# A change to a kernel

A Trainium2 kernel in raw Bass. Each change is traced through the code before it is run; then its result is given, and at the end why.

## The inputs

The reference program's inputs, by name, type and shape:

~~~text
x: float32 [2, 2048, 512]
ctx_1024: float32 [2, 77, 512]
L0_attn_W_in: float32 [1552, 512]
L0_attn_conv_w: float32 [1536, 4]
L0_attn_conv_b: float32 [1536]
L0_attn_A_param: float32 [16]
L0_attn_dt_bias: float32 [16]
L0_attn_W_out: float32 [512, 512]
L0_xattn_q_w: float32 [512, 512]
L0_xattn_q_b: float32 [512]
L0_xattn_k_w: float32 [512, 512]
L0_xattn_k_b: float32 [512]
L0_xattn_v_w: float32 [512, 512]
L0_xattn_v_b: float32 [512]
L0_xattn_o_w: float32 [512, 512]
L0_xattn_o_b: float32 [512]
L0_ffn_slot_query: float32 [1, 16, 512]
L0_ffn_d_Wq: float32 [512, 512]
L0_ffn_d_Wk: float32 [512, 512]
L0_ffn_d_Wv: float32 [512, 512]
L0_ffn_d_Wo: float32 [512, 512]
L0_ffn_d_bq: float32 [512]
L0_ffn_d_bk: float32 [512]
L0_ffn_d_bv: float32 [512]
L0_ffn_d_bo: float32 [512]
L0_ffn_c_Wq: float32 [512, 512]
L0_ffn_c_Wk: float32 [512, 512]
L0_ffn_c_Wv: float32 [512, 512]
L0_ffn_c_Wo: float32 [512, 512]
L0_ffn_c_bq: float32 [512]
L0_ffn_c_bk: float32 [512]
L0_ffn_c_bv: float32 [512]
L0_ffn_c_bo: float32 [512]
L0_ffn_e_ln_g: float32 [16, 512]
L0_ffn_e_ln_b: float32 [16, 512]
L0_ffn_e_W1: float32 [16, 512, 2048]
L0_ffn_e_b1: float32 [16, 2048]
L0_ffn_e_Wg: float32 [16, 512, 2048]
L0_ffn_e_bg: float32 [16, 2048]
L0_ffn_e_W2: float32 [16, 2048, 512]
L0_ffn_e_b2: float32 [16, 512]
~~~

## The kernel

This version passes the check below. Parts that the changes do not touch are left out, as marked.

~~~python
from contextlib import ExitStack
import concourse.bass as bass
import concourse.mybir as mybir
F32 = mybir.dt.float32
ALU = mybir.AluOpType
ACT = mybir.ActivationFunctionType
AX = mybir.AxisListType
P = 128
BATCH, SEQ, D = 2, 2048, 512
TOKENS = BATCH * SEQ
TILES = TOKENS // P
CHUNKS = SEQ // P
KC = D // P
HEADS = 16
HD = D // HEADS
HG = P // HD
GROUPS = HEADS // HG
TAPS = 4
HALO = TAPS - 1
CONV = 3 * D
CT = CONV // P
CTX = 77
SLOTS = 16
SROWS = HEADS * SLOTS
SM = SROWS // P
EXPERTS = 16
F = 2048
# ... lines 28 to 30 left out
UNIT = 4096
UNITS = 6
FQ = F // 4
def broadcast(ap, shape):
    return ap.broadcast_to(shape)
BT = 2 * P
BLOCKS = SEQ // BT
PAIRS = ((8, 9), (10, 11), (0, 1), (2, 3), (4, 5), (6, 7))
NP = len(PAIRS)
NX = 2
NCB = NP - NX
PROJ_W = HALO + BT
# ... lines 43 to 47 left out
PROJ1_AT = CONV1_AT - CT * PROJ_W
class Stage:
    def __init__(self, nc, tag, arena=None, room=0):
        self.nc, self.tag, self.stack, self.arena, self.room, self.used, self.taken = nc, tag, ExitStack(), arena, room, 0, []
# ... lines 52 to 58 left out
    def sb(self, name, shape):
# ... lines 60 to 66 left out
        return self.stack.enter_context(self.nc.sbuf_tensor(f"{self.tag}_{name}", shape, F32))
    def banks(self, n=8):
        return [self.stack.enter_context(self.nc.psum_tensor(f"{self.tag}_bank{i}", [P, 512], F32)) for i in range(n)]
# ... lines 70 to 84 left out
    for dst, src in ((hold["win"], io["WinT"][:, 0:CONV].rearrange("(k p) n -> p k n", p=P)), (hold["taps"], io["conv_w"]),
                     (hold["convb"], io["conv_b"]), (hold["wout"], io["WoutT"].rearrange("(k p) n -> p k n", p=P))):
# ... lines 87 to 102 left out
            last = nc.tensor.matmul(bank[:, i * BT:(i + 1) * BT], hold["win"][:, k, m * P:(m + 1) * P],
                                    hold["xT"][b % 2][:, k, :], start=(k == 0), stop=(k == KC - 1))
    last.then_inc(s["proj_done"], 1)
def take_pair(nc, act, hold, q, bank):
    s, b, taps, convb = hold["mix"], q // NP, hold["taps"], hold["convb"]
    m0 = PAIRS[q % NP][0]
    proj, conv = hold["proj"][b % 2], hold["conv"][b % 2]
# ... lines 110 to 118 left out
        last = nc.scalar.activation(conv[:, m0 + i, :], bank[:, i * BT:(i + 1) * BT], ACT.Identity, bias=convb[:, m0 + i:m0 + i + 1], scale=taps[:, m0 + i, HALO:TAPS])
# ... lines 120 to 122 left out
def weigh_taps(nc, act, hold, q):
    s, b, taps = hold["mix"], q // NP, hold["taps"]
# ... lines 125 to 134 left out
def add_taps(nc, pool, hold, q):
    s, b = hold["mix"], q // NP
    m0, n = PAIRS[q % NP][0], x_pairs(q)
    conv, product = hold["conv"][b % 2][:, m0:m0 + 2, :], hold["product"][(n - 1) % 2]
    pool.wait_ge(s["proj_out"], q + 1)
    pool.wait_ge(s["prod_done"], n)
    for k in range(HALO):
        if k:
            pool.wait_ge(s["convX_step"], 2 * (n - 1) + k)
        last = nc.gpsimd.tensor_tensor(conv, conv, product[:, k, :, :], ALU.add)
        last.then_inc(s["convX_step"] if k < HALO - 1 else s["convX"], 1)
def convolve(nc, dve, hold, q):
    s, b, taps = hold["mix"], q // NP, hold["taps"]
    m0, n = PAIRS[q % NP][0], cb_pairs(q)
    proj, conv = hold["proj"][b % 2], hold["conv"][b % 2]
# ... lines 150 to 160 left out
def tables_stage(nc, io, hold):
    with Stage(nc, "tab", hold["arena"], PROJ0_AT) as st:
# ... lines 163 to 177 left out
        norm = st.sb("norm", [P, BATCH, CHUNKS, HEADS])
# ... lines 179 to 194 left out
        bank = st.banks()
        PROJ, RATES = bank[6:8], bank[5]
# ... lines 197 to 209 left out
        with nc.Block() as block:
            @block.sync
            def _(sp):
# ... lines 213 to 242 left out
            def _(pool):
# ... lines 244 to 264 left out
            def _(pe):
# ... lines 266 to 293 left out
                        last = nc.tensor.transpose(bank[6 + b][:, sub * P:(sub + 1) * P], arow[:, b, sub * P:(sub + 1) * P], hold["ident"][:])
                    last.then_inc(s["a_turned"], 1)
                def project(q):
                    project_pair(nc, pe, hold, q, PROJ[q % 2])
# ... lines 298 to 324 left out
                        last = nc.tensor.transpose(RATES[:, (2 * b + i) * P:(2 * b + i + 1) * P], rate[:, b, i * 8:(i + 1) * 8, :], hold["ident"][:])
# ... lines 326 to 341 left out
            def _(act):
# ... lines 343 to 378 left out
            def _(dve):
# ... lines 380 to 405 left out
                running_sums(dve, bank[0][:], carry2, cume, CHUNKS, bank[1][:]).then_inc(s["norm_steps"], 1)
                dve.wait_ge(s["exp_ready"], 2)
                dve.wait_ge(s["norm_steps"], 1)
                nc.vector.tensor_tensor(norm[:], pos[:], cume[:], ALU.mult).then_inc(s["norm_steps"], 1)
                dve.wait_ge(s["norm_steps"], 2)
                nc.vector.reciprocal(rnorm[:], norm[:]).then_inc(s["norm_steps"], 1)
# ... lines 412 to 427 left out
def norm_factors(nc, dve, sem, first, x, stats):
# ... lines 429 to 432 left out
        last = nc.vector.bn_stats(stats[:, i, 0:6], x[i])
    last.then_inc(sem, 1)
    dve.wait_ge(sem, first + 1)
    nc.vector.memset(var, EPS)
    for i in range(n):
        last = nc.vector.bn_aggr(stats[:, i, 6:8], stats[:, i, 0:6])
    last.then_inc(sem, 1)
    dve.wait_ge(sem, first + 2)
    nc.vector.tensor_tensor(var, var, stats[:, 0:n, 7:8], ALU.add).then_inc(sem, 1)
    dve.wait_ge(sem, first + 3)
    nc.vector.tensor_scalar(y.bitcast(INT), var.bitcast(INT), 1, None, ALU.logical_shift_right).then_inc(sem, 1)
    dve.wait_ge(sem, first + 4)
    nc.vector.tensor_scalar(y.bitcast(INT), y.bitcast(INT), -1.0, float(MAGIC), ALU.mult, ALU.add).then_inc(sem, 1)
    for i in range(3):
        dve.wait_ge(sem, first + 5 + 3 * i)
        nc.vector.tensor_tensor(t, y, y, ALU.mult).then_inc(sem, 1)
        dve.wait_ge(sem, first + 6 + 3 * i)
        nc.vector.scalar_tensor_tensor(t, t, -0.5, var, ALU.mult, ALU.mult).then_inc(sem, 1)
        dve.wait_ge(sem, first + 7 + 3 * i)
        last = nc.vector.scalar_tensor_tensor(y, t, 1.5, y, ALU.add, ALU.mult)
        last.then_inc(sem, 1)
    dve.wait_ge(sem, first + LN_STEPS)
COLUMN_STEPS = 11
def norm_column(nc, dve, sem, first, x, stats):
# ... lines 457 to 459 left out
    dve.wait_ge(sem, first + 1)
    nc.vector.memset(var, EPS)
    nc.vector.bn_aggr(stats[:, 0, 6:8], stats[:, 0, 0:6]).then_inc(sem, 1)
    dve.wait_ge(sem, first + 2)
    nc.vector.tensor_scalar(var, var, stats[:, 0, 7:8], None, ALU.add)
    nc.vector.tensor_scalar(half, stats[:, 0, 7:8], EPS, -0.5, ALU.add, ALU.mult).then_inc(sem, 1)
    dve.wait_ge(sem, first + 3)
    nc.vector.tensor_scalar(y.bitcast(INT), var.bitcast(INT), 1, None, ALU.logical_shift_right).then_inc(sem, 1)
    dve.wait_ge(sem, first + 4)
    nc.vector.tensor_scalar(y.bitcast(INT), y.bitcast(INT), -1.0, float(MAGIC), ALU.mult, ALU.add).then_inc(sem, 1)
    for i in range(3):
        dve.wait_ge(sem, first + 5 + 2 * i)
        nc.vector.tensor_scalar(t, y, y, half, ALU.mult, ALU.mult).then_inc(sem, 1)
        dve.wait_ge(sem, first + 6 + 2 * i)
        nc.vector.tensor_scalar(y, t, 1.5, y, ALU.add, ALU.mult).then_inc(sem, 1)
    dve.wait_ge(sem, first + COLUMN_STEPS)
    return nc.vector.tensor_scalar(stats[:, 0, 11:12], stats[:, 0, 6:7], y, -1.0, ALU.mult, ALU.mult)
def layernorm(nc, dve, sem, first, x, stats, out):
    norm_factors(nc, dve, sem, first, x, stats)
# ... lines 479 to 486 stand in the diff
        scores = st.sb("scores", [P, HG, GROUPS, P])
        state = st.sb("state", [P, GROUPS, P])
        rateT = [st.sb(f"rateT{i}", [P, BATCH * GROUPS, P]) for i in range(2)]
        yT = st.sb("yT", [P, BATCH, D])
        xr = [st.sb(f"xr{i}", [P, BATCH, D]) for i in range(2)]
# ... lines 492 to 500 stand in the diff
        x1_v = io["x1"].rearrange("(b n) d -> n b d", b=BATCH)
        rate_v = io["rates"].rearrange("(c h n) t -> c h n t", c=CHUNKS, h=HG)
        LAST = CHUNKS - 1
        LAST_PAIR = BLOCKS * NP - 1
        def load_turned(sp, b):
            sp.wait_ge(s["proj_done"], NP * (b - 1))
            sp.dma_start(hold["xT"][b % 2][:], io["xT"][:, b * BT:(b + 1) * BT].rearrange("(k p) n -> p k n", p=P)).then_inc(xT_in[b % 2], 16)
        def load_rates(sp, c):
            wait_later(sp, s["yT_done"], 2 * (c - 1))
            for h in range(HG):
                sp.dma_start(rateT[c % 2][h * HD:(h + 1) * HD, :, :], broadcast(rate_v[c, h].unsqueeze(0), [HD, BATCH * GROUPS, P])).then_inc(rate_in[c % 2], 16)
        def load_residual(sp, c):
            wait_later(sp, s["res_done"], 2 * (c - 1))
            sp.dma_start(x_in[c % 2], x_v[c * P:(c + 1) * P, :, :]).then_inc(x_arrived[c % 2], 16)
# ... lines 515 to 520 stand in the diff
        def turn(pe, c):
            b, at = c // 2, (c % 2) * P
# ... lines 523 to 531 stand in the diff
                last = nc.tensor.transpose(XTURN[:, g * P:(g + 1) * P], conv[:, 8 + g, at:at + P], hold["ident"][:])
            last.then_inc(s["x_turned"], 1)
        def score(pe, c):
            at, conv = (c % 2) * P, hold["conv"][c // 2 % 2]
            wait_later(pe, s["res_done"], 2 * c)
            for g in range(GROUPS):
                for h in range(HG):
                    r = slice(h * HD, (h + 1) * HD)
                    last = nc.tensor.matmul(SCORE[h][:, g * P:(g + 1) * P], conv[r, 4 + g, at:at + P], conv[r, g, at:at + P], start=True, stop=True)
            last.then_inc(s["scores_done"], 1)
        def add_to_state(pe, c):
            pe.wait_ge(s["btok_done"], c + 1)
            pe.wait_ge(s["xs_done"], c + 1)
            for g in range(GROUPS):
                last = nc.tensor.matmul(STATE[:, g * P:(g + 1) * P], btok[:, g * P:(g + 1) * P], xs[:, g * P:(g + 1) * P], start=True, stop=True)
            last.then_inc(s["state_done"], 1)
# ... lines 548 to 553 stand in the diff
            for g in range(GROUPS):
                for h in range(HG):
                    hh = g * HG + h
                    last = nc.tensor.matmul(Y[h * HD:(h + 1) * HD, g * P:(g + 1) * P], xs[:, hh * HD:(hh + 1) * HD], scores[:, h, g, :],
                                            start=False, stop=True, skip_group_check=True)
            last.then_inc(s["y_done"], 1)
        def project_out(pe, c):
# ... lines 561 to 567 stand in the diff
            wait_later(act, s["state_done"], c)
            nc.scalar.activation(btok[:], BTURN[:], ACT.Copy).then_inc(s["btok_done"], 1)
        def take(act, q):
            if q <= LAST_PAIR:
                take_pair(nc, act, hold, q, PROJ[q % 2])
                if q % NP < NX:
                    weigh_taps(nc, act, hold, q)
        def normalise(act, c):
            u = c % 2
            act.wait_ge(s["stats_done"], c + 1)
            wait_later(act, x1_stored[u], 16 * (c // 2))
            for b in range(BATCH):
                last = nc.scalar.activation(x1[u][:, b, :], xr[u][:, b, :], ACT.Identity, bias=stats[u][:, b, 11:12], scale=stats[u][:, b, 9:10])
            last.then_inc(s["x1_done"], 1)
        def weigh_x(dve, c):
            dve.wait_ge(s["x_turned"], c + 1)
            wait_later(dve, s["y_done"], c)
            nc.vector.tensor_tensor(xs[:].rearrange("p (h d) -> p h d", h=HEADS), XTURN[:].rearrange("p (h d) -> p h d", h=HEADS),
                                    broadcast(hold["decay"][:, c, :].unsqueeze(2), [P, HEADS, HD]), ALU.mult).then_inc(s["xs_done"], 1)
# ... lines 587 to 593 stand in the diff
            dve.wait_ge(s["state_done"], c + 1)
            for h in range(HG):
                r = slice(h * HD, (h + 1) * HD)
                last = nc.vector.tensor_tensor(state[r, :, r], STATE[r, :].rearrange("p (g q) -> p g q", g=GROUPS)[:, :, r], state[r, :, r], ALU.add)
            last.then_inc(s["state_added"], 1)
        def rate_outputs(dve, c):
            dve.wait_ge(s["y_done"], c + 1)
            dve.wait_ge(rate_in[c % 2], 16 * HG * (c // 2 + 1))
            wait_later(dve, s["out_done"], 2 * c)
            for b in range(BATCH):
                nc.vector.tensor_tensor(yT[:, b, :], Y[:], rateT[c % 2][:, b * GROUPS:(b + 1) * GROUPS, :].rearrange("p g t -> p (g t)"), ALU.mult).then_inc(s["yT_done"], 1)
        def residual(dve, c):
            u = c % 2
            dve.wait_ge(x_arrived[u], 16 * (c // 2 + 1))
# ... lines 608 to 694 stand in the diff
    kind, half = unit // 2, unit % 2
    if kind < 2:
        src = (io["e_W1"], io["e_Wg"])[kind].rearrange("e (p k) f -> e p (k f)", p=P)[bass.ds(e, 1), :, half * UNIT:(half + 1) * UNIT]
        sp.dma_start(dst, src.rearrange("o p f -> (o p) f")).then_inc(arrived, 16)
# ... lines 699 to 707 stand in the diff
        x1b = [st.sb(f"x1b{i}", [P, D]) for i in range(2)]
        x1T = st.sb("x1T", [P, KC, P])
# ... lines 710 to 715 left out
        yT = st.sb("yT", [P, KC, P])
        xr = st.sb("xr", [P, D])
# ... lines 718 to 723 left out
        shift = st.sb("shift", [P, SM])
        alpha = st.sb("alpha", [P, SM])
# ... lines 726 to 733 stand in the diff
                    "den_done", "rden_done", "normed", "pr_turned", "prT_done", "av_done", "yT_done", "o_done", "x1b_done",
                    "res_done", "ln_step", "stats_done", "x2_done", "x2_turned", "x2T_done", "slot_sc", "slot_step", "slot_shift", "slot_alpha", "slot_exp", "slot_sum",
                    "slot_turned", "sp_prT_done", "z_done", "z_added")
        x1_in, x2_stored, x2T_stored = st.pair("x1_in"), st.pair("x2_stored"), st.pair("x2T_stored")
        LAST = TILES - 1
        def load(sp, t, u):
            wait_later(sp, s["mix_turned"], t - 1)
            wait_later(sp, s["x1b_done"], t - 1)
            sp.dma_start(x1[u][:], io["x1"][bass.ds(t * P, P), :]).then_inc(x1_in[u], 16)
# ... lines 743 to 745 left out
        def store_x2T(sp, t, u):
            sp.wait_ge(s["x2T_done"], t + 1)
# ... lines 748 to 753 stand in the diff
                last = nc.tensor.transpose(TOK[:, k * P:(k + 1) * P], x1[u][:, k * P:(k + 1) * P], hold["ident"][:])
            last.then_inc(s["mix_turned"], 1)
        def queries(pe, t):
# ... lines 757 to 759 left out
            for g in range(GROUPS):
                for k in range(KC):
                    last = nc.tensor.matmul(AV[:, g * P:(g + 1) * P], wq[:, k, g * P:(g + 1) * P], x1T[:, k, :],
                                            start=(k == 0), stop=(k == KC - 1))
# ... lines 764 to 769 stand in the diff
                    r = slice(h * HD, (h + 1) * HD)
                    last = nc.tensor.matmul(SC[:, h, g * CTX:(g + 1) * CTX], qT[r, g, :], hold["k"][r, b, g, :], start=True, stop=True)
            last.then_inc(s["sc_done"], 1)
# ... lines 773 to 776 left out
                    last = nc.tensor.transpose(SC[0:CTX, g, h * P:(h + 1) * P], pr[:, h * GROUPS + g, :], hold["ident"][:])
                last.then_inc(s["pr_turned"], 1)
        def weigh_values(pe, t, b):
            pe.wait_ge(s["qT_done"], min(t + 2, TILES) if isinstance(t, int) else t + 2)
            for g in range(GROUPS):
                pe.wait_ge(s["prT_done"], GROUPS * t + g + 1)
                for i in range(HG):
                    h, r = g * HG + i, i * HD
                    last = nc.tensor.matmul(AV[r:r + HD, g * P:(g + 1) * P], hold["v"][:, b, h * HD:(h + 1) * HD], prT[:, h, :],
                                            start=True, stop=True)
# ... lines 787 to 792 stand in the diff
            last.then_inc(s["o_done"], 1)
        def turn_x2(pe, t, u):
# ... lines 795 to 797 left out
                last = nc.tensor.transpose(TO[:, k * P:(k + 1) * P], x2[u][:, k * P:(k + 1) * P], hold["ident"][:])
# ... lines 799 to 811 left out
                last = nc.tensor.transpose(SLOT[:, SROWS + m * P:SROWS + (m + 1) * P], sp_pr[:, m, :], hold["ident"][:])
            last.then_inc(s["slot_turned"], 1)
        def weigh_tokens(pe, t, u):
            pe.wait_ge(s["sp_prT_done"], t + 1)
            for m, to in enumerate((TOK, TO)):
                if m == 0:
                    pe.wait_ge(s["x1T_done"], min(t + 4, TILES) if isinstance(t, int) else t + 4)
                else:
                    pe.wait_ge(s["res_done"], min(t + 2, TILES) if isinstance(t, int) else t + 2)
                nc.tensor.matmul(to[:], sp_prT[:, m * P:(m + 1) * P], x2[u][:], start=True, stop=True).then_inc(s["z_done"], 1)
        def take_x1T(act, t):
            act.wait_ge(s["mix_turned"], t + 1)
            wait_later(act, s["q_done"], t)
            nc.scalar.activation(x1T[:].rearrange("p k t -> p (k t)"), TOK[:], ACT.Copy).then_inc(s["x1T_done"], 1)
# ... lines 826 to 828 left out
        def take_x2T(act, t, u, half):
# ... lines 830 to 832 left out
            nc.scalar.activation(x2T[u][:].rearrange("p k t -> p (k t)"), TO[:], ACT.Copy).then_inc(s["x2T_done"], 1)
# ... lines 834 to 843 left out
        def take_probsT(act, t):
            wait_later(act, s["av_done"], t)
            for g in range(GROUPS):
                act.wait_ge(s["pr_turned"], GROUPS * t + g + 1)
                nc.scalar.activation(prT[:, g * HG:(g + 1) * HG, :].rearrange("p h t -> p (h t)"), SC[0:CTX, g, :], ACT.Copy).then_inc(s["prT_done"], 1)
        def scale_rows(act, t, u, half):
# ... lines 850 to 852 left out
            nc.scalar.activation(x2[u][:], xr[:], ACT.Identity, bias=stats[:, 0, 11:12], scale=stats[:, 0, 9:10]).then_inc(s["x2_done"], 1)
        def take_slotsT(act, t):
            act.wait_ge(s["slot_turned"], t + 1)
            wait_later(act, s["z_done"], 2 * t)
            nc.scalar.activation(sp_prT[:], SLOT[:, SROWS:2 * SROWS], ACT.Copy).then_inc(s["sp_prT_done"], 1)
        def take_yT(act, t):
            act.wait_ge(s["av_done"], t + 1)
            wait_later(act, s["o_done"], t)
            nc.scalar.activation(yT[:].rearrange("p k t -> p (k t)"), AV[:], ACT.Copy).then_inc(s["yT_done"], 1)
        def take_scores(dve, t, causal):
            src = scores
            dve.wait_ge(s["sc_done"], t + 1)
            wait_later(dve, s["pr_turned"], HG * t)
            if causal:
                nc.vector.tensor_tensor(probs, src, broadcast(hold["mask"][:].unsqueeze(1).unsqueeze(2), [P, HG, GROUPS, CTX]), ALU.add).then_inc(s["masked"], 1)
                src = probs
                dve.wait_ge(s["masked"], 1 if t == 0 else 2)
            nc.vector.tensor_reduce(top[:].rearrange("p (i h) -> p i h", i=HG), src, AX.X, ALU.max).then_inc(s["top_done"], 1)
# ... lines 871 to 873 left out
        def take_queries(dve, t):
            dve.wait_ge(s["q_done"], t + 1)
            wait_later(dve, s["sc_done"], t)
            nc.vector.tensor_tensor(qT[:], AV[:].rearrange("p (g t) -> p g t", g=GROUPS), broadcast(qbias[:].unsqueeze(2), [P, GROUPS, P]),
                                    ALU.add).then_inc(s["qT_done"], 1)
        def slot_maxima(dve, t, b):
# ... lines 880 to 882 left out
            first = 3 * t
            nc.vector.tensor_reduce(tile_top[:], SLOT[:, 0:SROWS].rearrange("p (m t) -> p m t", m=SM), AX.X, ALU.max).then_inc(s["slot_step"], 1)
            dve.wait_ge(s["slot_step"], first + 1)
            nc.vector.scalar_tensor_tensor(tile_top[:], tile_top[:], SCALE, hold["kbias"][:], ALU.mult, ALU.add).then_inc(s["slot_step"], 1)
            dve.wait_ge(s["slot_step"], first + 2)
            nc.vector.tensor_tensor(new_top[:], st_top, tile_top[:], ALU.max).then_inc(s["slot_step"], 1)
            dve.wait_ge(s["slot_step"], first + 3)
# ... lines 890 to 893 left out
        def denominators(dve, t):
            dve.wait_ge(s["exp_done"], t + 1)
            nc.vector.tensor_reduce(den[:], pr[:], AX.X, ALU.add).then_inc(s["den_done"], 1)
# ... lines 897 to 899 left out
        def slot_sums(dve, t, b):
            st_sum = hold["sum"][:, b, :]
            dve.wait_ge(s["slot_exp"], t + 1)
            nc.vector.tensor_tensor(st_sum, st_sum, alpha[:], ALU.mult).then_inc(s["slot_sum"], 1)
# ... lines 904 to 909 stand in the diff
                nc.vector.scalar_tensor_tensor(z, z, alpha[:, m:m + 1], of[:], ALU.mult, ALU.add).then_inc(s["z_added"], 1)
        def residual(dve, t, u):
            dve.wait_ge(s["o_done"], t + 1)
            dve.wait_ge(s["x1b_done"], t + 1)
            wait_later(dve, s["x2_done"], t)
            nc.vector.tensor_tensor(xr[:], TO[:], x1b[u][:], ALU.add).then_inc(s["res_done"], 1)
        def norm(dve, t):
            dve.wait_ge(s["res_done"], t + 1)
            norm_column(nc, dve, s["ln_step"], COLUMN_STEPS * t, xr[:], stats).then_inc(s["stats_done"], 1)
        def add_bias(pool, t, u, half):
            pool.wait_ge(x1_in[u], 16 * (half + 1))
            wait_later(pool, s["res_done"], t - 1)
            nc.gpsimd.tensor_tensor(x1b[u][:], x1[u][:], ob[:], ALU.add).then_inc(s["x1b_done"], 1)
        def normalise(pool, t):
            pool.wait_ge(s["rden_done"], t + 1)
            nc.gpsimd.tensor_tensor(pr[:], pr[:], broadcast(rden[:].unsqueeze(2), [P, HEADS, CTX]), ALU.mult).then_inc(s["normed"], 1)
        def tiles(eng, body):
# ... lines 927 to 935 left out
            alone(CHUNKS - 2, CHUNKS - 1, CHUNKS, CHUNKS + 1)
            loop(CHUNKS + 2, TILES - 2, 1)
            alone(TILES - 2, TILES - 1)
        def before(t, tiles):
# ... lines 940 to 958 stand in the diff
                        for unit in FIRST_UNITS[t]:
                            prefetch(sp, io, ring, ring_in, 0, unit)
                tiles(sp, step)
                store_x2(sp, LAST, 1)
                store_x2T(sp, LAST, 1)
                for u in range(2):
                    sp.wait_ge(x2_stored[u], 16 * TILES // 2)
# ... lines 966 to 977 stand in the diff
                        turn_x2(pe, t - 1, 1 - u)
                    if ahead(t, 2):
# ... lines 980 to 993 left out
                turn_x2(pe, LAST, 1)
                slot_scores(pe, LAST, 1)
                turn_slots(pe, LAST)
# ... lines 997 to 1002 stand in the diff
                def step(t, u, half, seq):
                    take_probsT(act, t)
                    if before(t, 1):
# ... lines 1006 to 1009 left out
                    if before(t, 1):
                        slot_exponents(act, t - 1)
                    if ahead(t, 1):
                        exponents(act, t + 1)
# ... lines 1014 to 1019 stand in the diff
                take_slotsT(act, LAST)
            @block.vector
# ... lines 1022 to 1037 stand in the diff
                    if ahead(t, 1):
                        take_scores(dve, t + 1, isinstance(t, int) and (t + 1) % CHUNKS == 0)
                    if before(t, 1):
                        slot_sums(dve, t - 1, seq(-1))
                    residual(dve, t, u)
# ... lines 1043 to 1048 stand in the diff
                slot_sums(dve, LAST, 1)
# ... lines 1050 to 1055 stand in the diff
                def step(t, u, half, seq):
# ... lines 1057 to 1062 stand in the diff
def experts_stage(nc, io, hold, ring, ring_in):
    with Stage(nc, "exp") as st:
        dwv, dwo = hold["dwv"], hold["dwo"]
# ... lines 1066 to 1099 left out
        bank = st.banks()
        slot_w_in = hold["slot_w_in"]
        s = st.sems("dbv_in", "rows_in", "comb_w_in", "zeros", "consts", "rsum_done", "zn_done", "zn_turned", "znT_done", "ao_done", "aoT_done",
# ... lines 1103 to 1112 left out
        def unit_of(pe, e, unit):
# ... lines 1114 to 1116 left out
            pe.wait_ge(ring_in[slot_of(unit, e)], 16 * (uses(unit, e) + 1))
# ... lines 1118 to 1126 left out
        def expert(pe, e, u, half):
            pe.wait_ge(s["hm_done"], e + 1)
            wait_later(pe, s["silu_done"], 2 * e)
            for w in range(2):
                for k in range(KC):
                    if k % 2 == 0:
                        weights = unit_of(pe, e, 2 * w + k // 2)
                    for q in range(4):
                        at = (k % 2) * F + q * FQ
# ... lines 1136 to 1147 left out
                last = nc.tensor.transpose(bank[2][:, i * P:(i + 1) * P], gu[:].rearrange("r (p i) -> r i p", i=4)[:, i, :], hold["ident"][:])
            last.then_inc(s["gu_turned"], 1)
            pe.wait_ge(s["guT_done"], e + 1)
            first = isinstance(e, int) and e == 0
# ... lines 1152 to 1185 left out
        with nc.Block() as block:
            @block.sync
            def _(sp):
# ... lines 1189 to 1227 left out
            def _(pool):
# ... lines 1229 to 1255 left out
            def _(pe):
# ... lines 1257 to 1284 left out
                    nc.tensor.matmul(out, o[:, k * P:(k + 1) * P], hold["ident"][0:ROWS, 0:ROWS], start=True, stop=False)
# ... lines 1286 to 1320 left out
            def _(act):
# ... lines 1322 to 1336 left out
            def _(dve):
# ... lines 1338 to 1346 left out
                for hh in range(HG):
                    r = slice(hh * HD, (hh + 1) * HD)
                    src = bank[4][r, :].rearrange("p (gb h q) -> p gb h q", h=HG, q=SLOTS)[:, :, hh, :].rearrange("p (g b) q -> p g b q", g=GROUPS)
# ... lines 1350 to 1398 left out
def combine_stage(nc, io, hold):
    with Stage(nc, "cmb") as st:
        STEPS = TILES // T2
# ... lines 1402 to 1409 left out
        xr = [st.sb(f"xr{i}", [P, T2, D]) for i in range(2)]
        stats = [st.sb(f"stats{i}", [P, T2, 12]) for i in range(2)]
        out = [st.sb(f"out{i}", [P, T2, D]) for i in range(2)]
        bank = st.banks()
# ... lines 1414 to 1416 left out
        LAST = STEPS - 1
        out_v = io["out"].rearrange("(t p) n -> p t n", p=P)
        def load_turned(sp, i, u):
            wait_later(sp, s["sc_done"], i - 1)
            fetch_turned(sp, io, hold, i, u)
# ... lines 1422 to 1424 left out
        def store(sp, i, u):
            sp.wait_ge(s["out_done"], i + 1)
            sp.dma_start(out_v[:, bass.ds(i * T2, T2), :], out[u][:]).then_inc(stored[u], 16)
        def score(pe, i, u, half, b):
            pe.wait_ge(x2T_in[u], 16 * (half + 1))
            wait_later(pe, s["sc_out"], i - 1)
            for j in range(T2):
                for k in range(KC):
                    last = nc.tensor.matmul(bank[u][:, j * SROWS:(j + 1) * SROWS], x2T[u][:, j, k, :], hold["m2"][:, b, k, :],
                                            start=(k == 0), stop=(k == KC - 1))
            last.then_inc(s["sc_done"], 1)
        def turn(pe, i, u):
            pe.wait_ge(s["normed"], i + 1)
            wait_later(pe, s["prT_done"], i - 1)
            for j in range(T2):
                for m in range(SM):
                    at = (j * SM + m) * P
                    last = nc.tensor.transpose(bank[2 + u][:, at:at + P], pr[u][:, j, m * P:(m + 1) * P], hold["ident"][:])
            last.then_inc(s["pr_turned"], 1)
        def project_out(pe, i, u, b):
            pe.wait_ge(s["prT_done"], i + 1)
            wait_later(pe, s["res_done"], i - 1)
            for j in range(T2):
                for m in range(SM):
                    last = nc.tensor.matmul(bank[4 + 2 * u + j][:], prT[u][:, j, m, :], hold["vo"][:, b, m, :], start=(m == 0), stop=(m == SM - 1))
                last.then_inc(s["o_done"], 1)
# ... lines 1451 to 1464 left out
        def residual(dve, i, u, half):
            dve.wait_ge(x2_in[u], 16 * (half + 1))
            wait_later(dve, s["out_done"], i - 1)
            for j in range(T2):
                dve.wait_ge(s["o_done"], T2 * i + j + 1)
                last = nc.vector.tensor_tensor(xr[u][:, j, :], bank[4 + 2 * u + j][:], x2[u][:, j, :], ALU.add)
            last.then_inc(s["res_done"], 1)
            dve.wait_ge(s["res_done"], i + 1)
            norm_factors(nc, dve, s["ln_step"], LN_STEPS * i, [xr[u][:, j, :] for j in range(T2)], stats[u])
            nc.vector.scalar_tensor_tensor(stats[u][:, :, 11:12], stats[u][:, :, 6:7], -1.0, stats[u][:, :, 9:10], ALU.mult, ALU.mult).then_inc(s["stats_done"], 1)
# ... lines 1475 to 1481 left out
        def normalise(act, i, u, half):
            act.wait_ge(s["stats_done"], i + 1)
            wait_later(act, stored[u], 16 * half)
            for j in range(T2):
                last = nc.scalar.activation(out[u][:, j, :], xr[u][:, j, :], ACT.Identity, bias=stats[u][:, j, 11:12], scale=stats[u][:, j, 9:10])
            last.then_inc(s["out_done"], 1)
# ... lines 1488 to 1509 left out
        def before(i, n):
            return not isinstance(i, int) or i >= n
        def ahead(i, n):
            return not isinstance(i, int) or i + n <= LAST
        with nc.Block() as block:
            @block.sync
            def _(sp):
# ... lines 1517 to 1529 left out
            def _(pe):
# ... lines 1531 to 1541 left out
            def _(act):
# ... lines 1543 to 1553 left out
            def _(dve):
# ... lines 1555 to 1565 left out
            def _(pool):
                for i in (0, 1):
                    softmax_shift(pool, i, i)
                    softmax_norm(pool, i, i)
                def step(i, u, half, seq):
                    if ahead(i, 2):
                        softmax_shift(pool, i + 2, u)
                        softmax_norm(pool, i + 2, u)
                steps(pool, step)
def decoder_layer(nc, io):
    with Stage(nc, "all") as keep:
        ring = keep.sb("ring", [P, UNITS, UNIT])
        ring_in = [nc.alloc_semaphore(f"ring_in{i}") for i in range(UNITS)]
        hold = dict(
            arena=ring[:].rearrange("p u n -> p (u n)"),
            ident=keep.sb("ident", [P, P]),
# ... lines 1582 to 1590 left out
        with Stage(nc, "att") as att:
# ... lines 1592 to 1595 left out
            hold["q_w"] = att.sb("q_w", [P, KC, D])
            hold["o_w"] = att.sb("o_w", [P, KC, D])
            hold["qbias"] = att.sb("qbias", [P, GROUPS])
            hold["cross_in"] = att.sem("cross_in")
            with Stage(nc, "mxw") as mxw:
                hold["win"] = mxw.sb("win", [P, KC, CONV])
                hold["wout"] = mxw.sb("wout", [P, KC, D])
                hold["taps"] = mxw.sb("taps", [P, CT, TAPS])
# ... lines 1604 to 1606 left out
                hold["conv"] = [shaped(hold["arena"][:, at:at + CT * BT], [P, CT, BT]) for at in (CONV0_AT, CONV1_AT)]
                hold["proj"] = [shaped(hold["arena"][:, at:at + CT * PROJ_W], [P, CT, PROJ_W]) for at in (PROJ0_AT, PROJ1_AT)]
                hold["product"] = [w[:].rearrange("p k n -> p (k n)")[:, 0:HALO * 2 * BT].rearrange("p (k m t) -> p k m t", k=HALO, m=2) for w in (hold["dwv"], hold["dwo"])]
                hold["xT_in"] = mxw.pair("xT_in")
# ... lines 1611 to 1618 stand in the diff
            hold["late"] = late
            hold["m2"] = shaped(late[:, 0:n], [P, BATCH, KC, SROWS])
# ... lines 1621 to 1655 left out
    io = {name: nc.dram_tensor(f"in_{name}", a.shape, F32, kind="ExternalInput").ap() for name, a in arrays.items()}
# ... lines 1657 to 1664 left out
~~~

## The check

Each version is built for the chip and then run in the instruction-level simulator with its race detector on. The run must end, and the outputs must be finite and agree with the reference within bounds. A version can fail by a data race, a semaphore race, a deadlock, NaN or inf, wrong values, a read of memory that it has not written, or a refusal by the build. The simulator fills memory that was never written with NaN and refuses most reads of bytes that still belong to an earlier tile.

## Change 1, to the kernel above

~~~diff
--- before.py
+++ after.py
@@ -479,8 +479,8 @@
     for i in range(len(x)):
         last = nc.vector.tensor_scalar(out[i], x[i], stats[:, i, 6:7], stats[:, i, 9:10], ALU.subtract, ALU.mult)
     return last
-def mixer_stage(nc, io, hold):
-    with Stage(nc, "mix", hold["arena"], PROJ1_AT) as st:
+def mixer_parts(nc, io, hold, st):
+    if True:
         wout = hold["wout"]
         btok = st.sb("btok", [P, D])
         xs = st.sb("xs", [P, D])
@@ -492,9 +492,9 @@
         stats = [st.sb(f"stats{i}", [P, BATCH, 12]) for i in range(2)]
         x_in = [hold["z"][:, i, :, :] for i in range(2)]
         x1 = [st.sb(f"x1_{i}", [P, BATCH, D]) for i in range(2)]
-        bank = st.banks()
-        PROJ, BTURN, XTURN, SCORE = bank[0:2], bank[2], bank[3], bank[4:8]
-        STATE, Y, OUT = BTURN, XTURN, SCORE[0:2]
+        bank, SC = hold["banks"], hold["score_banks"]
+        PROJ, BTURN, XTURN, SCORE = bank[0:2], bank[2], bank[3], [SC[:, i, :] for i in range(4)]
+        STATE, Y, OUT, LAST_OUT = BTURN, XTURN, SCORE[0:2], (bank[0][:], bank[3][:])
         s = hold["mix"]
         x_arrived, x1_stored, rate_in, xT_in = st.pair("x_arrived"), st.pair("x1_stored"), st.pair("rate_in"), hold["xT_in"]
         x_v = io["x"].rearrange("(b n) d -> n b d", b=BATCH)
@@ -515,6 +515,8 @@
         def store(sp, c):
             sp.wait_ge(s["x1_done"], c + 1)
             sp.dma_start(x1_v[c * P:(c + 1) * P, :, :], x1[c % 2][:]).then_inc(x1_stored[c % 2], 16)
+        def outputs(c):
+            return OUT if c < LAST else LAST_OUT
         def project(pe, q):
             if q <= LAST_PAIR:
                 project_pair(nc, pe, hold, q, PROJ[q % 2])
@@ -523,9 +525,10 @@
             conv = hold["conv"][b % 2]
             pe.wait_ge(s["convCB"], NCB * (b + 1))
             wait_later(pe, s["state_added"], c)
-            for g in range(GROUPS):
-                last = nc.tensor.transpose(BTURN[:, g * P:(g + 1) * P], conv[:, 4 + g, at:at + P], hold["ident"][:])
-            last.then_inc(s["b_turned"], 1)
+            if c < LAST:
+                for g in range(GROUPS):
+                    last = nc.tensor.transpose(BTURN[:, g * P:(g + 1) * P], conv[:, 4 + g, at:at + P], hold["ident"][:])
+                last.then_inc(s["b_turned"], 1)
             pe.wait_ge(s["convX"], NX * (b + 1))
             wait_later(pe, s["yT_done"], 2 * c)
             for g in range(GROUPS):
@@ -548,6 +551,7 @@
         def weigh_steps(pe, c):
             at, conv = (c % 2) * P, hold["conv"][c // 2 % 2]
             wait_later(pe, s["state_added"], c)
+            pe.wait_ge(s["xs_done"], c + 1)
             for g in range(GROUPS):
                 nc.tensor.matmul(Y[:, g * P:(g + 1) * P], state[:, g, :], conv[:, g, at:at + P], start=(g == 0), stop=False, skip_group_check=True)
             pe.wait_ge(s["scores_masked"], HG * c + HG)
@@ -561,7 +565,7 @@
             for b in range(BATCH):
                 pe.wait_ge(s["yT_done"], 2 * c + b + 1)
                 for g in range(GROUPS):
-                    last = nc.tensor.matmul(OUT[b][:], yT[:, b, g * P:(g + 1) * P], wout[:, g, :], start=(g == 0), stop=(g == GROUPS - 1))
+                    last = nc.tensor.matmul(outputs(c)[b], yT[:, b, g * P:(g + 1) * P], wout[:, g, :], start=(g == 0), stop=(g == GROUPS - 1))
                 last.then_inc(s["out_done"], 1)
         def take_b(act, c):
             act.wait_ge(s["b_turned"], c + 1)
@@ -587,7 +591,7 @@
         def mask_scores(dve, c):
             dve.wait_ge(s["scores_done"], c + 1)
             for h in range(HG):
-                nc.vector.tensor_tensor(scores[:, h, :, :], SCORE[h][:].rearrange("p (g l) -> p g l", g=GROUPS),
+                nc.vector.tensor_tensor(scores[:, h, :, :], SCORE[h].rearrange("p (g l) -> p g l", g=GROUPS),
                                         broadcast(hold["tri"][:].unsqueeze(1), [P, GROUPS, P]), ALU.mult).then_inc(s["scores_masked"], 1)
         def advance_state(dve, c):
             dve.wait_ge(s["y_done"], c + 1)
@@ -608,87 +612,17 @@
             wait_later(dve, s["x1_done"], c - 1)
             for b in range(BATCH):
                 dve.wait_ge(s["out_done"], 2 * c + b + 1)
-                nc.vector.tensor_tensor(xr[u][:, b, :], OUT[b][:], x_in[u][:, b, :], ALU.add).then_inc(s["res_done"], 1)
+                nc.vector.tensor_tensor(xr[u][:, b, :], outputs(c)[b], x_in[u][:, b, :], ALU.add).then_inc(s["res_done"], 1)
         def norm(dve, c):
             u = c % 2
             dve.wait_ge(s["res_done"], 2 * c + 2)
             wait_later(dve, s["x1_done"], c - 1)
             norm_factors(nc, dve, s["ln_step"], LN_STEPS * c, [xr[u][:, b, :] for b in range(BATCH)], stats[u])
             nc.vector.scalar_tensor_tensor(stats[u][:, :, 11:12], stats[u][:, :, 6:7], -1.0, stats[u][:, :, 9:10], ALU.mult, ALU.mult).then_inc(s["stats_done"], 1)
-        with nc.Block() as block:
-            @block.sync
-            def _(sp):
-                load_rates(sp, 0)
-                load_residual(sp, 0)
-                load_rates(sp, 1)
-                for c in range(CHUNKS):
-                    if c % 2 and c // 2 + 2 < BLOCKS:
-                        load_turned(sp, c // 2 + 2)
-                    if c + 1 <= LAST:
-                        load_residual(sp, c + 1)
-                    if 1 <= c and c + 1 <= LAST:
-                        load_rates(sp, c + 1)
-                    if c >= 2:
-                        store(sp, c - 2)
-                    if c == 1:
-                        for dst, src in ((hold["q_w"], io["q_w"]), (hold["o_w"], io["o_w"])):
-                            sp.dma_start(dst[:], src.rearrange("(k p) n -> p k n", p=P)).then_inc(hold["cross_in"], 16)
-                        sp.dma_start(hold["qbias"][:], io["q_b"]).then_inc(hold["cross_in"], 16)
-                store(sp, LAST - 1)
-                store(sp, LAST)
-                for u in range(2):
-                    sp.wait_ge(x1_stored[u], 16 * CHUNKS // 2)
-            @block.tensor
-            def _(pe):
-                pe.wait_ge(s["zeros"], 1)
-                project(pe, NP)
-                for c in range(CHUNKS):
-                    q = 3 * c + NP + 1
-                    turn(pe, c)
-                    score(pe, c)
-                    project(pe, q)
-                    add_to_state(pe, c)
-                    weigh_steps(pe, c)
-                    project(pe, q + 1)
-                    project_out(pe, c)
-                    project(pe, q + 2)
-            @block.scalar
-            def _(act):
-                take(act, NP)
-                for c in range(CHUNKS):
-                    q = 3 * c + NP + 1
-                    take_b(act, c)
-                    take(act, q)
-                    if c:
-                        normalise(act, c - 1)
-                    take(act, q + 1)
-                    take(act, q + 2)
-                normalise(act, LAST)
-            @block.gpsimd
-            def _(pool):
-                nc.gpsimd.memset(state[:], 0.0).then_inc(s["zeros"], 1)
-                for q in range(NP, LAST_PAIR + 1):
-                    if q % NP < NX:
-                        add_taps(nc, pool, hold, q)
-            @block.vector
-            def _(dve):
-                dve.wait_ge(s["zeros"], 1)
-                def taps(q):
-                    if q <= LAST_PAIR and q % NP >= NX:
-                        convolve(nc, dve, hold, q)
-                for c in range(CHUNKS):
-                    q = 3 * c + NP + 1
-                    weigh_x(dve, c)
-                    mask_scores(dve, c)
-                    taps(q)
-                    rate_outputs(dve, c)
-                    advance_state(dve, c)
-                    if c:
-                        norm(dve, c - 1)
-                    taps(q + 1)
-                    residual(dve, c)
-                    taps(q + 2)
-                norm(dve, LAST)
+        return dict(load_turned=load_turned, load_rates=load_rates, load_residual=load_residual, store=store, project=project, turn=turn, score=score,
+                    add_to_state=add_to_state, weigh_steps=weigh_steps, project_out=project_out, take_b=take_b, take=take, normalise=normalise,
+                    weigh_x=weigh_x, mask_scores=mask_scores, advance_state=advance_state, rate_outputs=rate_outputs, residual=residual, norm=norm,
+                    state=state, x1_stored=x1_stored, last_pair=LAST_PAIR)
 def prefetch(sp, io, ring, ring_in, e, unit):
     fetch_unit(sp, io, ring[:, unit, :], ring_in[unit], e, unit)
 def fetch_unit(sp, io, dst, arrived, e, unit):
@@ -699,9 +633,16 @@
     else:
         src = io["e_W2"].rearrange("e (q p s) n -> e p q (s n)", q=4, p=P)[bass.ds(e, 1), :, 2 * half:2 * half + 2, :]
         sp.dma_start(dst.rearrange("p (q n) -> p q n", q=2), src.rearrange("o p q n -> (o p) q n")).then_inc(arrived, 16)
-FIRST_UNITS = {1: (0, 1), CHUNKS - 2: (2, 3), CHUNKS: (4, 5)}
-def cross_stage(nc, io, hold, ring, ring_in):
-    with Stage(nc, "crs") as st:
+FIRST_UNITS = {2: (0, 1), CHUNKS - 2: (2, 3), CHUNKS: (4, 5)}
+def mixer_cross_stage(nc, io, hold, ring, ring_in):
+    with Stage(nc, "mix", hold["arena"], PROJ1_AT) as mt:
+        hold["banks"] = mt.banks(4)
+        hold["score_banks"] = mt.stack.enter_context(nc.psum_tensor("mix_scores", [P, HG, 512], F32))
+        first = mixer_parts(nc, io, hold, mt)
+        with Stage(nc, "crs", hold["win"][:].rearrange("p k n -> p (k n)"), KC * CONV) as st:
+            cross_rows(nc, io, hold, ring, ring_in, st, first)
+def cross_rows(nc, io, hold, ring, ring_in, st, first):
+    if True:
         wq, wo, qbias = hold["q_w"], hold["o_w"], hold["qbias"]
         ob = st.sb("ob", [P, D])
         x1 = [st.sb(f"x1_{i}", [P, D]) for i in range(2)]
@@ -726,8 +667,8 @@
         tile_sum = st.sb("tile_sum", [P, SM])
         sp_pr = st.sb("sp_pr", [P, SM, P])
         sp_prT = st.sb("sp_prT", [P, SROWS])
-        SC = st.stack.enter_context(nc.psum_tensor("crs_scores", [P, HG, 512], F32))
-        AV, TO, SLOT, TOK = st.banks(4)
+        SC, (TO, AV, TOK, SLOT) = hold["score_banks"], hold["banks"]
+        mix = hold["mix"]
         scores = SC[:, :, 0:HG * CTX].rearrange("p i (h s) -> p i h s", s=CTX)
         probs = pr[:].rearrange("p (i h) s -> p i h s", i=HG)
         s = st.sems("ob_in", "zeros", "mix_turned", "x1T_done", "q_done", "qT_done", "sc_done", "masked", "top_done", "shifted", "exp_done",
@@ -748,6 +689,8 @@
             sp.dma_start(io["x2T"][bass.ds(t * P, P), :], x2T[u][:].rearrange("p k t -> p (k t)")).then_inc(x2T_stored[u], 16)
         def turn_x1(pe, t, u, half):
             pe.wait_ge(x1_in[u], 16 * (half + 1))
+            if isinstance(t, int) and t == 0:
+                pe.wait_ge(mix["state_added"], CHUNKS - 1)
             wait_later(pe, s["z_added"], 2 * (t - 3))
             wait_later(pe, s["x1T_done"], t)
             for k in range(KC):
@@ -764,6 +707,8 @@
             last.then_inc(s["q_done"], 1)
         def score(pe, t, b):
             pe.wait_ge(s["qT_done"], t + 1)
+            if isinstance(t, int) and t == 0:
+                pe.wait_ge(mix["scores_masked"], HG * CHUNKS)
             wait_later(pe, s["prT_done"], HG * t)
             for g in range(GROUPS):
                 for h in range(HG):
@@ -787,6 +732,8 @@
             last.then_inc(s["av_done"], 1)
         def project_out(pe, t):
             pe.wait_ge(s["yT_done"], t + 1)
+            if isinstance(t, int) and t == 0:
+                pe.wait_ge(mix["res_done"], BATCH * CHUNKS)
             wait_later(pe, s["x2T_done"], t)
             for k in range(KC):
                 last = nc.tensor.matmul(TO[:], yT[:, k, :], wo[:, k, :], start=(k == 0), stop=(k == KC - 1))
@@ -904,6 +851,8 @@
             dve.wait_ge(s["slot_sum"], 2 * t + 1)
             nc.vector.tensor_tensor(st_sum, st_sum, tile_sum[:], ALU.add).then_inc(s["slot_sum"], 1)
         def add_tokens(dve, t, b):
+            if isinstance(t, int) and t == 0:
+                dve.wait_ge(s["zeros"], 1)
             for m, of in enumerate((TOK, TO)):
                 z = hold["z"][:, b, m, :]
                 dve.wait_ge(s["z_done"], 2 * t + m + 1)
@@ -940,19 +889,45 @@
             return not isinstance(t, int) or t >= tiles
         def ahead(t, tiles):
             return not isinstance(t, int) or t + tiles <= LAST
+        END = CHUNKS - 1
+        MAIN = first["last_pair"]
         with nc.Block() as block:
             @block.sync
             def _(sp):
-                load(sp, 0, 0)
-                load(sp, 1, 1)
-                sp.dma_start(ob[:], broadcast(io["o_b"].rearrange("(o n) -> o n", o=1), [P, D])).then_inc(s["ob_in"], 16)
+                first["load_rates"](sp, 0)
+                first["load_residual"](sp, 0)
+                first["load_rates"](sp, 1)
+                for c in range(CHUNKS):
+                    if c % 2 and c // 2 + 2 < BLOCKS:
+                        first["load_turned"](sp, c // 2 + 2)
+                    if c + 1 <= END:
+                        first["load_residual"](sp, c + 1)
+                    if 1 <= c and c + 1 <= END:
+                        first["load_rates"](sp, c + 1)
+                    if c >= 2:
+                        first["store"](sp, c - 2)
+                    if c == 1:
+                        for dst, src in ((hold["q_w"], io["q_w"]), (hold["o_w"], io["o_w"])):
+                            sp.dma_start(dst[:], src.rearrange("(k p) n -> p k n", p=P)).then_inc(hold["cross_in"], 16)
+                        sp.dma_start(hold["qbias"][:], io["q_b"]).then_inc(hold["cross_in"], 16)
+                    if c == END - 1:
+                        sp.wait_ge(mix["proj_done"], MAIN + 1)
+                        for u in range(2):
+                            sp.wait_ge(first["x1_stored"][u], 16)
+                        load(sp, 0, 0)
+                        load(sp, 1, 1)
+                        sp.dma_start(ob[:], broadcast(io["o_b"].rearrange("(o n) -> o n", o=1), [P, D])).then_inc(s["ob_in"], 16)
                 def step(t, u, half, seq):
                     if ahead(t, 2):
                         load(sp, t + 2, u)
                     if before(t, 1):
                         store_x2(sp, t - 1, 1 - u)
                         store_x2T(sp, t - 1, 1 - u)
+                    if isinstance(t, int) and t < 2:
+                        first["store"](sp, END - 1 + t)
                     if isinstance(t, int) and t == 2:
+                        for w in range(2):
+                            sp.wait_ge(first["x1_stored"][w], 16 * CHUNKS // 2)
                         for dst, src in ((hold["dwv"], io["d_Wv"]), (hold["dwo"], io["d_Wo"])):
                             sp.dma_start(dst[:], src.rearrange("(k p) n -> p k n", p=P)).then_inc(hold["slot_w_in"], 16)
                     if isinstance(t, int) and t in FIRST_UNITS:
@@ -966,12 +941,28 @@
                     sp.wait_ge(x2T_stored[u], 16 * TILES // 2)
             @block.tensor
             def _(pe):
+                pe.wait_ge(mix["zeros"], 1)
+                first["project"](pe, NP)
+                for c in range(END):
+                    q = 3 * c + NP + 1
+                    first["turn"](pe, c)
+                    first["score"](pe, c)
+                    first["project"](pe, q)
+                    first["add_to_state"](pe, c)
+                    first["weigh_steps"](pe, c)
+                    first["project"](pe, q + 1)
+                    first["project_out"](pe, c)
+                    first["project"](pe, q + 2)
+                first["turn"](pe, END)
                 pe.wait_ge(hold["cross_in"], 3 * 16)
                 turn_x1(pe, 0, 0, 0)
+                first["score"](pe, END)
                 queries(pe, 0)
                 turn_x1(pe, 1, 1, 0)
+                first["weigh_steps"](pe, END)
                 score(pe, 0, 0)
                 queries(pe, 1)
+                first["project_out"](pe, END)
                 def step(t, u, half, seq):
                     turn_probs(pe, t)
                     if before(t, 1):
@@ -997,6 +988,15 @@
                 weigh_tokens(pe, LAST, 1)
             @block.scalar
             def _(act):
+                first["take"](act, NP)
+                for c in range(END):
+                    q = 3 * c + NP + 1
+                    first["take_b"](act, c)
+                    first["take"](act, q)
+                    if c:
+                        first["normalise"](act, c - 1)
+                    first["take"](act, q + 1)
+                    first["take"](act, q + 2)
                 take_x1T(act, 0)
                 take_x1T(act, 1)
                 exponents(act, 0)
@@ -1014,6 +1014,8 @@
                     if before(t, 1):
                         take_slotsT(act, t - 1)
                     scale_rows(act, t, u, half)
+                    if isinstance(t, int) and t < 2:
+                        first["normalise"](act, END - 1 + t)
                 tiles(act, step)
                 take_x2T(act, LAST, 1, TILES // 2 - 1)
                 slot_exponents(act, LAST)
@@ -1022,16 +1024,35 @@
             def _(dve):
                 nc.vector.memset(hold["top"][:], NEG)
                 nc.vector.memset(hold["sum"][:], 0.0)
-                nc.vector.memset(hold["z"][:], 0.0).then_inc(s["zeros"], 1)
-                dve.wait_ge(s["zeros"], 1)
+                dve.wait_ge(mix["zeros"], 1)
+                def taps(q):
+                    if q <= MAIN and q % NP >= NX:
+                        convolve(nc, dve, hold, q)
+                for c in range(END):
+                    q = 3 * c + NP + 1
+                    first["weigh_x"](dve, c)
+                    first["mask_scores"](dve, c)
+                    taps(q)
+                    first["rate_outputs"](dve, c)
+                    first["advance_state"](dve, c)
+                    if c:
+                        first["norm"](dve, c - 1)
+                    taps(q + 1)
+                    first["residual"](dve, c)
+                    taps(q + 2)
+                first["weigh_x"](dve, END)
+                first["mask_scores"](dve, END)
                 dve.wait_ge(hold["cross_in"], 3 * 16)
                 take_queries(dve, 0)
+                first["rate_outputs"](dve, END)
                 take_scores(dve, 0, True)
                 denominators(dve, 0)
+                take_queries(dve, 1)
+                first["residual"](dve, END)
                 def step(t, u, half, seq):
                     if before(t, 2):
                         add_tokens(dve, t - 2, seq(-2))
-                    if ahead(t, 1):
+                    if ahead(t, 1) and before(t, 1):
                         take_queries(dve, t + 1)
                     if before(t, 1):
                         slot_maxima(dve, t - 1, seq(-1))
@@ -1043,6 +1064,8 @@
                     if ahead(t, 1):
                         denominators(dve, t + 1)
                     norm(dve, t)
+                    if isinstance(t, int) and t < 2:
+                        first["norm"](dve, END - 1 + t)
                 tiles(dve, step)
                 add_tokens(dve, LAST - 1, 1)
                 slot_maxima(dve, LAST, 1)
@@ -1050,6 +1073,10 @@
                 add_tokens(dve, LAST, 1)
             @block.gpsimd
             def _(pool):
+                nc.gpsimd.memset(first["state"][:], 0.0).then_inc(mix["zeros"], 1)
+                for q in range(NP, MAIN + 1):
+                    if q % NP < NX:
+                        add_taps(nc, pool, hold, q)
                 pool.wait_ge(s["ob_in"], 16)
                 add_bias(pool, 0, 0, 0)
                 normalise(pool, 0)
@@ -1057,6 +1084,9 @@
                     if ahead(t, 1):
                         add_bias(pool, t + 1, 1 - u, half + u)
                         normalise(pool, t + 1)
+                    if isinstance(t, int) and t == 0:
+                        pool.wait_ge(mix["res_done"], BATCH * CHUNKS)
+                        nc.gpsimd.memset(hold["z"][:], 0.0).then_inc(s["zeros"], 1)
                 tiles(pool, step)
 ROWS = BATCH * SLOTS
 EXTRA = 3
@@ -1611,8 +1641,7 @@
                 hold["mixer_in"] = mxw.sem("mixer_in")
                 hold["mix"] = mxw.sems(*MIXER_SEMS)
                 tables_stage(nc, io, hold)
-                mixer_stage(nc, io, hold)
-            cross_stage(nc, io, hold, ring, ring_in)
+                mixer_cross_stage(nc, io, hold, ring, ring_in)
         with Stage(nc, "slt") as slt:
             late = slt.sb("late", [P, UNIT])
             n = BATCH * KC * SROWS
~~~

### Trace

1. The hunks in order.
- `mixer_parts`: takes its stage from the caller. Banks come from `hold["banks"]` (4) plus `SC`. `LAST_OUT` is banks 0 and 3.
- `outputs(c)`: chooses `OUT` or `LAST_OUT`.
- `turn`: skips the BTURN transposes at c = 15.
- `weigh_steps`: adds a wait on `xs_done`.
- `project_out` and `residual`: use `outputs(c)`. `mask_scores` reads an AP.
- The mixer Block is removed and a dict is returned.
- `FIRST_UNITS` key 1 becomes 2. `mixer_cross_stage` gives the `crs` stage the bytes of `win` as its arena.
- Cross banks become TO=0, AV=1, TOK=2, SLOT=3, with `SC` shared.
- Extra t = 0 waits go into `turn_x1`, `score`, `project_out` and `add_tokens`.
- All five engine programs are merged, with the END = 15 mixer work interleaved. The memset of `z` moves to gpsimd.
- `decoder_layer`: one call, inside `mxw`.

2. PSUM size. `mt.banks(4)` gives 4 banks and `[P, HG, 512]` gives HG = 128/32 = 4 more, so 8 of 8. The tables stage has exited by then. `SCORE[h]` is an AP, and its slices and `.rearrange` are valid. `LAST_OUT` holds APs, and `OUT` is a slice of the AP list, so `outputs(c)[b]` is an AP in both cases.

3. Bank 0 (PROJ[0], LAST_OUT[0], TO). The last pair is 8*6-1 = 47. The loop q = 3c+7 reaches 46, 47 and 48 at c = 13, so every pair is projected and taken before c = 15. `turn(15)` waits `convCB >= 4*8` and `convX >= 2*8`, which follow every `take_pair` read of banks 0 and 1. Could TO be written before `residual(15)` has read it? The cross `project_out(0)` waits `res_done >= 32`, which closes it.

4. Bank 3 (XTURN, Y, LAST_OUT[1], SLOT). `weigh_x(15)` reads XTURN, and `weigh_steps(15)` now waits `xs_done >= 16` before it writes Y. That replaces the wait that left with `add_to_state(15)`. Batch 1 of `project_out(15)` waits `yT_done >= 32`, so both reads of Y are over. Batch 0 goes to bank 0 while Y may still be read. SLOT is first used once x2 of tile 0 exists, which comes through the cross residual, later on DVE than `residual(15)`.

5. Bank 2 (BTURN, STATE, TOK). `turn_x1(0)` waits `state_added >= 15`. `advance_state` runs for c = 0..14, giving exactly 15. No `turn` touches BTURN at 15 and `take_b(15)` is not called, so `b_turned` stays at 15 with no waiter for 16. Bank 1 becomes AV in `queries(0)`, after the waits of step 3.

6. Shared score banks. `score(15)` waits `res_done >= 30`, so OUT of chunk 14 has been read. The cross `score(0)` waits `scores_masked >= 64` = 4*16. Each group has its own start flag, and `weigh_steps` clears the whole of bank 3 at g = 0 as before; nothing else accumulates there meanwhile.

7. Does the merged start deadlock? PE: `turn(15)`, `turn_x1(0)`, `score(15)`, `queries(0)`, `turn_x1(1)`, `weigh_steps(15)`, `score(0)`, `queries(1)`, `project_out(15)`. DVE: `weigh_x(15)`, `mask_scores(15)`, `take_queries(0)`, `rate_outputs(15)`, `take_scores(0)`, `denominators(0)`, `take_queries(1)`, `residual(15)`. `scores_done` 16 needs x1 tile 0, loaded at SP's c = 14. `q_done` 1 needs `take_x1T(0)`, which ACT reaches after its loop. `turn_x1(1)` needs `x1T_done` 1. `y_done` 16 needs masking, already done. `score(0)` needs `qT_done` 1, before `rate_outputs`. `exp_done` 1 comes from `exponents(0)` on ACT. `out_done` 32 needs `yT_done` 32. No printed wait points backwards; lines 757 to 759 are not shown.

8. SP. At c = 14 it waits `proj_done >= 48`, already issued by PE at c = 13, and `x1_stored[u] >= 16`. Could a later store meet that wait? `normalise(2)` waits `x1_stored[0] >= 16` before `store(2)` can be issued, so store 0 alone supplies the first 16. In step 0 `load(2)` reads chunk 2. Its store is ordered, because `store(12)` waited `x1_done >= 13` and `normalise(12)` waited 96, covering stores 0 to 10 of even parity. `load(3)` is covered likewise through `normalise(13)`. `store(14)` and `store(15)` go out in steps 0 and 1, and step 2 waits 128 on both semaphores, before `load(14)` at step 12.

9. The last norms. `residual(15)` waits `x1_done >= 14`, met by `normalise(13)` in ACT's c = 14 trip. DVE step 0 runs `norm(14)` and ACT step 0 `normalise(14)`; step 1 does 15. `norm(15)` rewrites `stats[1]` after `x1_done >= 14`. SP's `store(14)` blocks step 0 only after `load(2)` is issued, and `load(3)` precedes `store(15)`, so PE is not starved.

10. `win` as arena. Who writes those bytes first? The x1 and `ob` loads follow `proj_done` 48. `x1b` follows `ob_in`; x1T, qT, pr and the rest descend from `mix_turned` or `q_done`. The early DVE memsets touch only `top` and `sum`, outside this arena. They carry no increment now, but later DVE increments and waits on its own semaphores (`ln_step`, for one) come before `slot_maxima`.

11. Ring, `dwv`, `dwo`. Most mixer tiles, and conv, lie in the ring, and `product` lies in `dwv`/`dwo`. Both refills start at step 2, after the 128 waits. The final store follows `normalise(15)`, hence all matmul reads, and `convX` 16, hence every `add_taps`. Moving key 1 to 2 is what puts the ring refill behind the 128 waits.

12. `z`. It is x_in for the mixer. gpsimd zeroes it after `res_done >= 32`, legal as SBUF. `add_tokens(0)`, at t = 2, waits `zeros`. In step 0 gpsimd's `normalise(1)` needs `rden_done` 2, which DVE step 0 supplies without `z`.

13. `take_queries(1)` moved before the steps, and `before(t, 1)` removes it from step 0, so `q_done`/`qT_done` counts stay one per tile. A register t keeps it. `first = 3 * t` in `slot_maxima` is local and hides nothing that function uses.

14. Space. Printed cross tiles exceed the 6144 floats of `win`, and `wout` now stays live beside them. The total cannot be formed, because `Stage.sb` and many holds are left out; this remains the open risk.

15. Forecast: banks, counts and orders close. The riskiest new access is the x1 reload overlapping the mixer's stores, and writing `win` while projections could still read it; `sp.wait_ge(mix["proj_done"], MAIN + 1)` with the `x1_stored` waits closes them. A pass is expected, with SBUF space the main residual doubt.

Verdict before the run: it passes the check (chance of passing: 80 in 100).

### Result

The version passed the check.

## Why change 1 passed

A near version failed with a data race:

~~~text
PsumBankConflict: PSUM bank conflict (core 0): PE WRITE(mix_bank3) and the earlier DVE READ(mix_bank3) both use PSUM bank 3, partitions 0-31, and nothing orders them: the earlier instruction is DVE instruction #695 and engine PE is only synchronized with DVE instructions through #694.
Prior Instruction I-6309 : DVE TensorTensor wait:S[mxw_y_done]>=15 out=[dt.float32@all_ring_set+512:[[24576, 128], [1, 512]]] in=[dt.float32@mix_bank3_set:[[512, 128], [1, 512]], dt.float32@mxw_decay_set+240:[[256, 128], [1, 16], [0, 32]]] op=AluOpType.mult  update:S[mxw_xs_done]++1
[cut]
~~~

From that version to this one:

~~~diff
--- before.py
+++ after.py
@@ -552,4 +552,5 @@
             at, conv = (c % 2) * P, hold["conv"][c // 2 % 2]
             wait_later(pe, s["state_added"], c)
+            pe.wait_ge(s["xs_done"], c + 1)
             for g in range(GROUPS):
                 nc.tensor.matmul(Y[:, g * P:(g + 1) * P], state[:, g, :], conv[:, g, at:at + P], start=(g == 0), stop=False, skip_group_check=True)
~~~

The weakest point is bank 3 at chunk 15. There it is `XTURN`, read by `weigh_x(15)`, and `Y`, written by `weigh_steps(15)`.

For chunks 0 to 14, `add_to_state` runs first on PE and waits `xs_done`, so the read is over before `Y` is written. The merged tail has no `add_to_state(15)`. The waits left ahead of the first `Y` matmul do not cover the read. `state_added >= 15` comes from chunk 14, and the `scores_masked` wait stands after the first group of matmuls.

The near version's message shows this. I-6309 waits `mxw_y_done>=15`, reads `mix_bank3` and the decay at offset 240 = 15*16, so it is `weigh_x(15)`. It is DVE #695, and PE was synchronised only through #694. The PE instruction's text is cut; likely it is the first `Y` matmul of chunk 15.

The added `pe.wait_ge(s["xs_done"], c + 1)` waits for 16, the increment I-6309 itself carries. The deciding rule is in the message: same bank, same partitions, no order. The Trainium skill's PSUM page adds that a TensorE write meeting a VectorE read in one bank and quadrant raises a collision on trn2. Neither version's chip behaviour was run.

The trace in hindsight. The forecast was right. Step 4 decided it: it names `xs_done >= 16` as replacing the wait that went with `add_to_state(15)`. Step 15 ranks the x1 reload and the reuse of `win` as riskiest and does not return to that line.

Step 14 is false in "Printed cross tiles exceed the 6144 floats of `win`": the `st.sb` declarations printed sum to 4614 floats. Only tiles whose declarations are left out, such as `pr` at 1232 and two `x2` at 1024, carry it past 6144. The result settles that doubt: the build found space.

Step 3 rests on left-out lines of `convolve` and `take_pair`, step 12 on the left-out `rden_done` increment, and step 7 on the unseen waits of `queries`. The run found no deadlock.

To carry over. When the last trip of a loop is peeled and one call is dropped from it, list the waits inside that call and check whether a later write to a shared PSUM bank on the same engine relied on them.
